# A change to a kernel

A Trainium2 kernel in Tile for eight cores. Each change is traced through the code before it is run; then its result is given, and at the end why.

## The inputs

From the reference program:

~~~python
kernel_name = 'mk_flamingo_gated_d1_seqx_r8_0825c8'
~~~

The reference program's inputs, by name, type and shape, before any split over the cores:

~~~text
x: bfloat16 [16, 64, 256]
ctx_1024: bfloat16 [16, 64, 128]
g_xattn: bfloat16 [1]
g_ffn: bfloat16 [1]
L0_xattn_Wq: bfloat16 [256, 2048]
L0_xattn_Wk: bfloat16 [128, 2048]
L0_xattn_Wv: bfloat16 [128, 2048]
L0_xattn_Wo: bfloat16 [2048, 256]
L0_xattn_gq: bfloat16 [128]
L0_xattn_gk: bfloat16 [128]
L0_ffn_ln1_w: bfloat16 [256]
L0_ffn_ln2_w: bfloat16 [256]
L0_ffn_wq: bfloat16 [256, 2048]
L0_ffn_wk: bfloat16 [256, 2048]
L0_ffn_wv: bfloat16 [256, 2048]
L0_ffn_wo: bfloat16 [2048, 256]
L0_ffn_gate_w: bfloat16 [16, 256]
L0_ffn_eg_w: bfloat16 [16, 176, 256]
L0_ffn_eu_w: bfloat16 [16, 176, 256]
L0_ffn_ed_w: bfloat16 [16, 256, 176]
L0_ffn_sg_w: bfloat16 [352, 256]
L0_ffn_su_w: bfloat16 [352, 256]
L0_ffn_sd_w: bfloat16 [256, 352]
~~~

## The kernel

This version passes the check below.

~~~python
import numpy as np
import concourse.bass as bass
from concourse import mybir
BF = mybir.dt.bfloat16
F32 = mybir.dt.float32
ACT = mybir.ActivationFunctionType
ALU = mybir.AluOpType
AX = mybir.AxisListType
ET = mybir.EngineType
R8 = ("core_a", "core_b", "hbm")
def input_shard_spec():
    return {
        "x": (R8, None, None),
        "ctx_1024": (R8, None, None),
        "L0_ffn_eg_w": (R8, None, None),
        "L0_ffn_eu_w": (R8, None, None),
        "L0_ffn_ed_w": (R8, None, None),
    }
def kernel(tc, ins, outs):
    nc = tc.nc
    with (
        tc.sbuf_pool(name="w", bufs=1) as W,
        tc.sbuf_pool(name="a", bufs=1) as A,
        tc.sbuf_pool(name="d", bufs=3) as D,
        tc.sbuf_pool(name="m", bufs=4) as M,
        tc.psum_pool(name="pp", bufs=4) as PP,
        tc.psum_pool(name="ps", bufs=2) as PS,
        tc.psum_pool(name="po", bufs=1) as PO,
        tc.psum_pool(name="pt", bufs=1) as PT,
        tc.manual_schedule(engines={ET.PE, ET.SP, ET.Activation, ET.DVE, ET.Pool}),
    ):
        body(tc, nc, ins, outs, W, A, D, M, PP, PS, PO, PT)
def body(tc, nc, ins, outs, W, A, D, M, PP, PS, PO, PT):
    out = outs[0]
    groups = [list(range(8))]
    GR = [(0, 8), (8, 12), (12, 16)]
    nc.scalar.preload_act_table_set("natural_log_exp_and_others")
    ident = A.tile([128, 128], BF, name="ident")
    nc.gpsimd.memset(ident[:], 0.0)
    nc.gpsimd.affine_select(out=ident[:], in_=ident[:], pattern=[[-1, 128]], compare_op=ALU.not_equal,
                            fill=1.0, base=0, channel_multiplier=1)
    ones = A.tile([128, 64], BF, name="ones")
    nc.vector.memset(ones[:], 1.0)
    eps = A.tile([128, 4], F32, name="eps")
    for i, v in enumerate((1e-5, 1e-11, 128e-5, 1e-6)):
        nc.vector.memset(eps[:, i:i + 1], v)
    xt = A.tile([128, 256], BF, name="xt")
    nc.sync.dma_start(out=xt[:], in_=ins["x"].rearrange("b s c -> (b s) c"))
    ctx = A.tile([128, 128], BF, name="ctx")
    nc.sync.dma_start(out=ctx[:], in_=ins["ctx_1024"].rearrange("b s c -> (b s) c"))
    parn = A.tile([6, 128], BF, name="parn")
    nc.gpsimd.dma_start(out=parn[0:1, :], in_=ins["L0_xattn_gq"].rearrange("(o p) -> o p", o=1))
    nc.gpsimd.dma_start(out=parn[1:2, :], in_=ins["L0_xattn_gk"].rearrange("(o p) -> o p", o=1))
    nc.gpsimd.dma_start(out=parn[2:4, :], in_=ins["L0_ffn_ln1_w"].rearrange("(k p) -> k p", p=128))
    nc.gpsimd.dma_start(out=parn[4:6, :], in_=ins["L0_ffn_ln2_w"].rearrange("(k p) -> k p", p=128))
    gg = A.tile([128, 2], F32, name="gg")
    nc.gpsimd.dma_start(out=gg[:, 0:1], in_=ins["g_xattn"].rearrange("(o p) -> o p", o=1).broadcast_to([128, 1]))
    nc.gpsimd.dma_start(out=gg[:, 1:2], in_=ins["g_ffn"].rearrange("(o p) -> o p", o=1).broadcast_to([128, 1]))
    def load_n(name, parts, kk):
        ts = []
        w = 2048 // parts
        v = ins[name].rearrange("(k p) n -> p k n", p=128)
        for i in range(parts):
            t = W.tile([128, kk, w], BF, name=f"{name}_{i}")
            nc.sync.dma_start(out=t[:], in_=v[:, :, i * w:(i + 1) * w])
            ts.append(t)
        return ts
    def load_o(name):
        ts = []
        v = ins[name].rearrange("(h p) n -> p h n", p=128)
        for i in range(2):
            t = W.tile([128, 8, 256], BF, name=f"{name}_{i}")
            nc.sync.dma_start(out=t[:], in_=v[:, i * 8:(i + 1) * 8, :])
            ts.append(t)
        return ts
    Wk = load_n("L0_xattn_Wk", 2, 1)
    Wq = load_n("L0_xattn_Wq", 4, 2)
    Wv = load_n("L0_xattn_Wv", 2, 1)
    Wo = load_o("L0_xattn_Wo")
    egn = W.tile([128, 2, 3, 256], BF, name="egn")
    edn = W.tile([128, 2, 384], BF, name="edn")
    mf = np.where(np.tril(np.ones((64, 64))) > 0, 0.0, -1e9).astype(np.float32)
    mtab = nc.inline_tensor(np.concatenate([mf, mf], 0))
    mask = A.tile([128, 64], BF, name="mask")
    nc.gpsimd.dma_start(out=mask[:], in_=mtab[:, :])
    gate = A.tile([16, 256], BF, name="gate")
    nc.gpsimd.dma_start(out=gate[:], in_=ins["L0_ffn_gate_w"][:, :])
    pid = nc.gpsimd.partition_id()
    for m, (e, s) in enumerate((("L0_ffn_eg_w", "L0_ffn_sg_w"), ("L0_ffn_eu_w", "L0_ffn_su_w"))):
        nc.sync.dma_start(out=egn[:, m, 0:2, :], in_=ins[e][:, 0:128, :].rearrange("e p d -> p e d"))
        nc.gpsimd.dma_start(out=egn[96:128, m, 2, :], in_=ins[s][bass.ds(pid * 32, 32), :])
        for x in range(2):
            nc.sync.dma_start(out=egn[x * 48:(x + 1) * 48, m, 2, :], in_=ins[e][x, 128:176, :])
    edv = ins["L0_ffn_ed_w"].rearrange("e (k p) i -> p e k i", p=128)
    for x in range(2):
        nc.sync.dma_start(out=edn[:, :, x * 128:(x + 1) * 128], in_=edv[:, x, :, 0:128])
        nc.sync.dma_start(out=edn[:, :, 256 + x * 48:256 + (x + 1) * 48], in_=edv[:, x, :, 128:176])
    nc.gpsimd.dma_start(out=edn[:, :, 352:384],
                        in_=ins["L0_ffn_sd_w"][:, bass.ds(pid * 32, 32)].rearrange("(k p) i -> p k i", p=128))
    wq_k = [None] * 4
    for i in range(2):
        for j, nm in enumerate(("L0_ffn_wq", "L0_ffn_wk")):
            t = W.tile([128, 2, 1024], BF, name=f"{nm}{i}")
            last_qk = nc.sync.dma_start(out=t[:], in_=ins[nm].rearrange("(k p) n -> p k n", p=128)[:, :, i * 1024:(i + 1) * 1024])
            wq_k[j * 2 + i] = t
    wq, wk = wq_k[0:2], wq_k[2:4]
    wv = load_n("L0_ffn_wv", 2, 2)
    sgn = W.tile([96, 2, 256], BF, name="sgn")
    nc.sync.dma_start(out=sgn[:, 0, :], in_=ins["L0_ffn_sg_w"][256:352, :])
    nc.sync.dma_start(out=sgn[:, 1, :], in_=ins["L0_ffn_su_w"][256:352, :])
    sdn = W.tile([128, 2, 96], BF, name="sdn")
    nc.sync.dma_start(out=sdn[:], in_=ins["L0_ffn_sd_w"][:, 256:352].rearrange("(k p) i -> p k i", p=128))
    wo = load_o("L0_ffn_wo")
    tg = A.tile([128, 2], F32, name="tg")
    t_e = A.tile([128, 2], F32, name="t_e")
    t_s = A.tile([128, 2], F32, name="t_s")
    def tanh_act():
        nc.scalar.activation(t_e[:], gg[:], ACT.Abs)
        nc.scalar.activation(t_e[:], t_e[:], ACT.Exp, scale=-2.0)
        nc.scalar.activation(t_s[:], gg[:], ACT.Sign)
    def tanh_dve():
        nc.vector.tensor_scalar(out=tg[:], in0=t_e[:], scalar1=1.0, scalar2=None, op0=ALU.add)
        nc.vector.reciprocal(tg[:], tg[:])
        nc.vector.tensor_scalar(out=t_e[:], in0=t_e[:], scalar1=-1.0, scalar2=1.0, op0=ALU.mult, op1=ALU.add)
        nc.vector.tensor_mul(tg[:], tg[:], t_e[:])
        nc.vector.tensor_mul(tg[:], tg[:], t_s[:])
    tpb = PT.tile([128, 2, 512], BF, name="tpb")
    turn = [0]
    def tp_tile(n, w):
        turn[0] ^= 1
        return tpb[:, turn[0], 0:n * w].rearrange("p (n w) -> p n w", n=n)
    def warm(n, rows=128):
        w = PP.tile([128, 512], F32, name="warm", tag="mm")
        for _ in range(n):
            nc.tensor.matmul(w[0:64, :], lhsT=ones[:], rhs=ones[:, 0:1].broadcast_to([128, 512]),
                             start=True, stop=True)
    def copy(eng, out, in_):
        if eng == "a":
            nc.scalar.copy(out, in_)
        else:
            nc.vector.tensor_copy(out, in_)
    def stats(src, key):
        st = A.tile([128, 6], F32, name=f"st{key}")
        mv = A.tile([128, 2], F32, name=f"mv{key}")
        nc.vector.bn_stats(st[:], src)
        nc.vector.bn_aggr(mv[:], st[:])
        return mv
    def rsqrt(src, scale, bias, key, n=1):
        r = A.tile([128, n], F32, name=f"rs{key}")
        nc.scalar.activation(r[:], src, ACT.Ln, scale=scale, bias=bias)
        nc.scalar.activation(r[:], r[:], ACT.Exp, scale=-0.5)
        return r
    def transpose2(src, key, par=None, wcol=0):
        ps = tp_tile(2, 128)
        for k in range(2):
            nc.tensor.transpose(ps[:, k, :], src[:, k * 128:(k + 1) * 128], ident[:])
        dst = A.tile([128, 2, 128], BF, name=f"T{key}")
        if par is None:
            nc.vector.tensor_copy(dst[:], ps)
        else:
            nc.vector.tensor_scalar(out=dst[:, 0, :], in0=ps[:, 0, :], scalar1=par[:, wcol:wcol + 1],
                                    scalar2=None, op0=ALU.mult)
            nc.scalar.activation(dst[:, 1, :], ps[:, 1, :], ACT.Copy, scale=par[:, wcol + 1:wcol + 2])
        return dst
    warm(8)
    mv0 = stats(xt[:], "0")
    rs0 = rsqrt(mv0[:, 1:2], 1.0, eps[:, 0:1], "0")
    h0 = A.tile([128, 256], BF, name="h0")
    nc.vector.tensor_scalar(out=h0[:], in0=xt[:], scalar1=mv0[:, 0:1], scalar2=rs0[:, 0:1],
                            op0=ALU.subtract, op1=ALU.mult)
    ctp = tp_tile(1, 128)
    nc.tensor.transpose(ctp[:, 0, :], ctx[:], ident[:])
    ctxT = A.tile([128, 1, 128], BF, name="ctxT")
    nc.scalar.copy(ctxT[:], ctp)
    h0T = transpose2(h0, "0")
    kT = A.tile([128, 16, 128], BF, name="kT")
    ksq = A.tile([128, 16, 128], BF, name="ksq")
    par = A.tile([128, 6], F32, name="par")
    gqk = A.tile([128, 1], F32, name="gqk")
    for g in range(4):
        ps = PP.tile([128, 4, 128], F32, name="ps", tag="mm")
        for j in range(4):
            h = g * 4 + j
            nc.tensor.matmul(ps[:, j, :], lhsT=Wk[h // 8][:, 0, (h % 8) * 128:(h % 8 + 1) * 128], rhs=ctxT[:, 0, :],
                             start=True, stop=True)
        if g == 0:
            parp = tp_tile(1, 6)
            nc.tensor.transpose(parp[:, 0, :], parn[:], ident[0:6, 0:6])
            nc.vector.tensor_copy(par[:], parp[:, 0, :])
            nc.vector.tensor_mul(gqk[:], par[:, 0:1], par[:, 1:2])
        nc.scalar.activation(ksq[:, g * 4:g * 4 + 4, :], ps[:], ACT.Square)
        nc.vector.tensor_scalar(out=kT[:, g * 4:g * 4 + 4, :], in0=ps[:], scalar1=gqk[:, 0:1], scalar2=None,
                                op0=ALU.mult)
    def proj_T(w, hT, dst, g, eng, sq=None, sqe=None):
        ps = PP.tile([128, 4, 128], F32, name="ps", tag="mm")
        for j in range(4):
            h = g * 4 + j
            per = 16 // len(w)
            for k in range(2):
                nc.tensor.matmul(ps[:, j, :], lhsT=w[h // per][:, k, (h % per) * 128:(h % per + 1) * 128],
                                 rhs=hT[:, k, :], start=(k == 0), stop=(k == 1))
        d = dst[:, g * 4:g * 4 + 4, :]
        copy(eng, d, ps[:])
        if sq is not None:
            sqe.tensor_mul(sq[:, g * 4:g * 4 + 4, :], d, d)
    def proj_V(wsrc, aT, kk, dst, g, engs):
        for b in range(2):
            ps = PP.tile([128, 4, 128], F32, name="ps", tag="mm")
            for k in range(kk):
                for p in range(2):
                    w = wsrc[g][:, k, :].rearrange("p (h t d) -> p t h d", t=2, d=128)[:, p, :, :]
                    nc.tensor.matmul(ps[p * 64:(p + 1) * 64, :, :], lhsT=aT[:, k, b * 64:(b + 1) * 64], rhs=w,
                                     start=(k == 0), stop=(k == kk - 1), skip_group_check=True)
            copy(engs[b], dst[:, b, g * 4:(g + 1) * 4, :], ps[:])
    def scores(qT, kTt, gr, masked):
        h0_, h1_ = gr
        n = h1_ - h0_
        s = PS.tile([128, n, 64], F32, name="s", tag="s")
        if masked:
            for b in range(2):
                nc.tensor.matmul(s[b * 64:(b + 1) * 64, :, :], lhsT=ident[:, b * 64:(b + 1) * 64],
                                 rhs=mask[:].unsqueeze(1).broadcast_to([128, n, 64]), start=True, stop=False,
                                 skip_group_check=True)
        for j in range(n):
            h = h0_ + j
            for b in range(2):
                nc.tensor.matmul(s[b * 64:(b + 1) * 64, j, :], lhsT=qT[:, h, b * 64:(b + 1) * 64],
                                 rhs=kTt[:, h, b * 64:(b + 1) * 64], start=not masked, stop=True,
                                 skip_group_check=True)
        return s
    def p_transpose(P, gr, eng):
        n = (gr[1] - gr[0]) // 2
        pt = tp_tile(n, 128)
        for j in range(n):
            nc.tensor.transpose(pt[:, j, :], P[:, 2 * j:2 * j + 2, :], ident[:])
        pts = D.tile([128, n, 128], BF, name="pts", tag="pts")
        copy(eng, pts[:], pt)
        return pts
    def pv(gr, pts, V, oT):
        n = (gr[1] - gr[0]) // 2
        opp = [PP.tile([128, n, 128], F32, name=f"ops{p}", tag="mm") for p in range(2)]
        for hp in range(n):
            for b in range(2):
                for p in range(2):
                    nc.tensor.matmul(opp[p][:, hp, b * 64:(b + 1) * 64],
                                     lhsT=V[p * 64:(p + 1) * 64, b, gr[0] // 2 + hp, :],
                                     rhs=pts[p * 64:(p + 1) * 64, hp, b * 64:(b + 1) * 64],
                                     start=True, stop=True)
        oTv = oT[:, gr[0]:gr[1], :].rearrange("p (h t) q -> p t h q", t=2)
        nc.vector.tensor_copy(oTv[:, 0, :, :], opp[0][:])
        nc.scalar.copy(oTv[:, 1, :, :], opp[1][:])
    def oproj(oT, wo_t, o_ps, gr):
        for h in range(*gr):
            nc.tensor.matmul(o_ps[:], lhsT=oT[:, h, :], rhs=wo_t[h // 8][:, h % 8, :], start=(h == 0), stop=(h == 15))
    def bc(t, n):
        return t[:].unsqueeze(2).broadcast_to([128, n, 64])
    def exp_sum(S, scale, n):
        P = D.tile([128, n, 64], BF, name="P", tag="P")
        nc.scalar.activation(P[:], S[:], ACT.Exp, scale=scale)
        sm = D.tile([128, n], F32, name="sm", tag="sm")
        nc.vector.tensor_reduce(out=sm[:], in_=P[:], axis=AX.X, op=ALU.add)
        nc.vector.reciprocal(sm[:], sm[:])
        return P, sm
    def norm(eng, P, sm, n):
        Pn = D.tile([128, n, 64], BF, name="Pn", tag="Pn")
        eng.tensor_mul(Pn[:], P[:], bc(sm, n))
        return Pn
    def attn_out(Ps, V, oT, o_ps, wo_t, engs):
        pts = []
        for i, gr in enumerate(GR):
            pts.append(p_transpose(Ps[i], gr, engs[i]))
            if i >= 1:
                oproj(oT, wo_t, o_ps, GR[i - 1])
            pv(gr, pts[i], V, oT)
        oproj(oT, wo_t, o_ps, GR[-1])
    qT = A.tile([128, 16, 128], BF, name="qT")
    qsq = A.tile([128, 16, 128], BF, name="qsq")
    Rk = A.tile([128, 16, 64], F32, name="Rk")
    rq = A.tile([128, 16], F32, name="rq")
    def rk_make(g):
        ps = PS.tile([128, 8, 64], F32, name="rkp", tag="s")
        for b in range(2):
            nc.tensor.matmul(ps[b * 64:(b + 1) * 64, :, :], lhsT=ones[:, 0:64],
                             rhs=ksq[:, g * 8:(g + 1) * 8, b * 64:(b + 1) * 64], start=True, stop=True,
                             skip_group_check=True)
        nc.scalar.activation(Rk[:, g * 8:(g + 1) * 8, :], ps[:], ACT.Ln, scale=1.0 / 128, bias=eps[:, 0:1])
        nc.scalar.activation(Rk[:, g * 8:(g + 1) * 8, :], Rk[:, g * 8:(g + 1) * 8, :], ACT.Exp, scale=-0.5)
    def rq_make(gr):
        sqp = PO.tile([128, gr[1] - gr[0]], F32, name="sqp", tag="o")
        for h in range(*gr):
            nc.tensor.matmul(sqp[:, h - gr[0]:h - gr[0] + 1], lhsT=qsq[:, h, :], rhs=ones[:, 0:1], start=True, stop=True)
        r = rq[:, gr[0]:gr[1]]
        nc.scalar.activation(r, sqp[:], ACT.Ln, scale=1.0, bias=eps[:, 2:3])
        nc.scalar.activation(r, r, ACT.Exp, scale=-0.5)
    def soft0_a(gr, s):
        n = gr[1] - gr[0]
        S = D.tile([128, n, 64], F32, name="S", tag="S")
        nc.vector.tensor_mul(S[:], s[:], Rk[:, gr[0]:gr[1], :])
        mx = D.tile([128, n], F32, name="mx", tag="mx")
        nc.vector.reduce_max(mx[:], S[:], axis=AX.X)
        nc.vector.tensor_sub(S[:], S[:], bc(mx, n))
        return S
    def soft0_b(gr, S, eng):
        n = gr[1] - gr[0]
        eng.tensor_mul(S[:], S[:], rq[:, gr[0]:gr[1]].unsqueeze(2).broadcast_to([128, n, 64]))
        return exp_sum(S, 1.0, n)
    V0 = A.tile([128, 2, 8, 128], BF, name="V0")
    proj_T(Wq, h0T, qT, 0, "a", qsq, nc.gpsimd)
    rk_make(0)
    proj_T(Wq, h0T, qT, 1, "d", qsq, nc.gpsimd)
    s0 = scores(qT, kT, GR[0], False)
    S0 = soft0_a(GR[0], s0)
    proj_T(Wq, h0T, qT, 2, "a", qsq, nc.gpsimd)
    rk_make(1)
    rq_make((0, 8))
    s1 = scores(qT, kT, GR[1], False)
    S1 = soft0_a(GR[1], s1)
    proj_T(Wq, h0T, qT, 3, "a", qsq, nc.vector)
    s2 = scores(qT, kT, GR[2], False)
    tanh_act()
    proj_V(Wv, ctxT, 1, V0, 0, "aa")
    rq_make((8, 16))
    P0, m0 = soft0_b(GR[0], S0, nc.gpsimd)
    S2 = soft0_a(GR[2], s2)
    Pn0 = norm(nc.gpsimd, P0, m0, 8)
    P1, m1 = soft0_b(GR[1], S1, nc.vector)
    proj_V(Wv, ctxT, 1, V0, 1, "aa")
    P2, m2 = soft0_b(GR[2], S2, nc.gpsimd)
    Pn1 = norm(nc.vector, P1, m1, 4)
    Pn2 = norm(nc.vector, P2, m2, 4)
    tanh_dve()
    own = [W.tile([128, 768], BF, name=f"own{c}") for c in range(3)]
    gT = W.tile([128, 2, 16], BF, name="gT")
    def own_t(c):
        ps = PP.tile([128, 6, 128], BF, name="tpe", tag="mm")
        for m in range(2):
            for k in range(2):
                nc.tensor.transpose(ps[:, m * 2 + k, :], egn[:, m, c, k * 128:(k + 1) * 128], ident[:])
        for k in range(2):
            nc.tensor.transpose(ps[:, 4 + k, :], edn[:, k, c * 128:(c + 1) * 128], ident[:])
        copy("a", own[c][:].rearrange("p (a j) -> p a j", a=6), ps[:])
    o0 = PO.tile([128, 256], F32, name="o0", tag="o")
    oT = A.tile([128, 16, 128], BF, name="oT0")
    attn_out([Pn0, Pn1, Pn2], V0, oT, o0, Wo, "aaa")
    x1 = A.tile([128, 256], F32, name="x1")
    nc.vector.scalar_tensor_tensor(out=x1[:], in0=o0[:], scalar=tg[:, 0:1], in1=xt[:], op0=ALU.mult, op1=ALU.add)
    mv1 = stats(x1[:], "1")
    c1 = rsqrt(mv1[:, 1:2], 1.0 + 1e-6, eps[:, 1:2], "c1")
    h1 = A.tile([128, 256], BF, name="h1")
    nc.vector.tensor_scalar(out=h1[:], in0=x1[:], scalar1=mv1[:, 0:1], scalar2=c1[:, 0:1],
                            op0=ALU.subtract, op1=ALU.mult)
    own_t(0)
    own_t(1)
    h1T = transpose2(h1, "1", par, 2)
    rs1 = rsqrt(mv1[:, 1:2], 1.0, eps[:, 0:1], "1")
    hid = A.tile([128, 256], F32, name="hid")
    nc.gpsimd.tensor_scalar(out=hid[:], in0=x1[:], scalar1=mv1[:, 0:1], scalar2=rs1[:, 0:1],
                            op0=ALU.subtract, op1=ALU.mult)
    q2 = A.tile([128, 16, 128], BF, name="q2")
    k2 = A.tile([128, 16, 128], BF, name="k2")
    sc = float(1.0 / np.sqrt(128.0))
    def soft1(gr, s):
        n = gr[1] - gr[0]
        S = D.tile([128, n, 64], F32, name="S", tag="S")
        mx = D.tile([128, n], F32, name="mx", tag="mx")
        nc.vector.reduce_max(mx[:], s[:], axis=AX.X)
        nc.vector.tensor_sub(S[:], s[:], bc(mx, n))
        return S
    V2 = A.tile([128, 2, 8, 128], BF, name="V2")
    proj_T(wq, h1T, q2, 0, "a")
    proj_T(wk, h1T, k2, 0, "d")
    proj_T(wq, h1T, q2, 1, "a")
    proj_T(wk, h1T, k2, 1, "d")
    proj_T(wq, h1T, q2, 2, "a")
    s0 = scores(q2, k2, GR[0], True)
    proj_T(wk, h1T, k2, 2, "a")
    S0 = soft1(GR[0], s0)
    proj_T(wq, h1T, q2, 3, "a")
    P0, m0 = exp_sum(S0, sc, 8)
    s1 = scores(q2, k2, GR[1], True)
    proj_T(wk, h1T, k2, 3, "a")
    S1 = soft1(GR[1], s1)
    s2 = scores(q2, k2, GR[2], True)
    proj_V(wv, h1T, 2, V2, 0, "aa")
    P1, m1 = exp_sum(S1, sc, 4)
    S2 = soft1(GR[2], s2)
    proj_V(wv, h1T, 2, V2, 1, "aa")
    P2, m2 = exp_sum(S2, sc, 4)
    own_t(2)
    gps = PP.tile([128, 2, 16], BF, name="tpg", tag="mm")
    for k in range(2):
        nc.tensor.transpose(gps[:, k, :], gate[:, k * 128:(k + 1) * 128], ident[0:16, 0:16])
    copy("a", gT[:], gps[:])
    wall = [W.tile([128, 8, 768], BF, name=f"wall{c}") for c in range(3)]
    cwx = A.tile([128, 8, 128], BF, name="cwx")
    nc.gpsimd.memset(cwx[:, :, 96:128], 1.0)
    with tc.collective(replica_groups=groups, shared_outs=[w[:] for w in wall], sems=3) as cc:
        incs = []
        for c in range(3):
            incs.append(cc.remote_dma_broadcast_einops(wall[c][:], own[c][:], remote_sem=cc.sems[c],
                                                       repeat="R p f -> S p R f"))
            if c == 0:
                tc.add_manual_dep(cc.last_trigger.ins, last_qk.ins.name,
                                  mybir.DependencyInfo(mybir.DependencyClass.Sync, mybir.DependencyReason.DATA),
                                  reason="weights of the attention go first")
        for c in range(3):
            cc.wait_inc(cc.sems[c], incs[c], acquire=[wall[c][:]])
    Pn0 = norm(nc.gpsimd, P0, m0, 8)
    Pn1 = norm(nc.vector, P1, m1, 4)
    Pn2 = norm(nc.vector, P2, m2, 4)
    sgT = W.tile([128, 2, 2, 96], BF, name="sgT")
    sdT = W.tile([96, 2, 128], BF, name="sdT")
    def shared_t():
        ps = PP.tile([128, 6, 128], BF, name="tps", tag="mm")
        for m in range(2):
            for k in range(2):
                nc.tensor.transpose(ps[:, m * 2 + k, 0:96], sgn[:, m, k * 128:(k + 1) * 128], ident[0:96, 0:96])
        for k in range(2):
            nc.tensor.transpose(ps[0:96, 4 + k, :], sdn[:, k, :], ident[:])
        copy("a", sgT[:].rearrange("p m k j -> p (m k) j"), ps[:, 0:4, 0:96])
        copy("a", sdT[:], ps[0:96, 4:6, :])
    shared_t()
    o1 = PO.tile([128, 256], F32, name="o1", tag="o")
    oT = A.tile([128, 16, 128], BF, name="oT1")
    attn_out([Pn0, Pn1, Pn2], V2, oT, o1, wo, "aaa")
    x2 = A.tile([128, 256], F32, name="x2")
    nc.vector.tensor_add(x2[:], o1[:], hid[:])
    junk = A.tile([128, 256], F32, name="junk")
    ss2 = A.tile([128, 1], F32, name="ss2")
    nc.scalar.activation(junk[:], x2[:], ACT.Square, accum_out=ss2[:])
    r2 = rsqrt(ss2[:], 1.0 / 256, eps[:, 3:4], "r2")
    nc.scalar.preload_act_table_set("silu_and_others")
    t = A.tile([128, 256], BF, name="t")
    nc.vector.tensor_scalar(out=t[:], in0=x2[:], scalar1=r2[:, 0:1], scalar2=None, op0=ALU.mult)
    warm(6)
    tT = transpose2(t, "t", par, 4)
    lg = PS.tile([128, 16], F32, name="lg", tag="s")
    for k in range(2):
        nc.tensor.matmul(lg[:], lhsT=tT[:, k, :], rhs=gT[:, k, :], start=(k == 0), stop=(k == 1))
    cw = A.tile([128, 16], BF, name="cw")
    base = A.tile([128, 256], F32, name="base")
    def router():
        top = A.tile([128, 8], F32, name="top")
        nc.vector.max(top[:], lg[:])
        lx = A.tile([128, 16], F32, name="lx")
        nc.vector.tensor_scalar(out=lx[:], in0=lg[:], scalar1=top[:, 0:1], scalar2=None, op0=ALU.subtract)
        th = A.tile([128, 16], F32, name="th")
        nc.scalar.activation(th[:], lx[:], ACT.Tanh, scale=0.5)
        mk = A.tile([128, 16], F32, name="mk")
        nc.vector.tensor_scalar(out=mk[:], in0=lg[:], scalar1=top[:, 5:6], scalar2=None, op0=ALU.is_ge)
        den = A.tile([128, 16], F32, name="den")
        nc.vector.tensor_scalar(out=den[:], in0=th[:], scalar1=-1.0, scalar2=1.0, op0=ALU.mult, op1=ALU.add)
        nc.vector.reciprocal(den[:], den[:])
        ex = A.tile([128, 16], F32, name="ex")
        nc.vector.scalar_tensor_tensor(out=ex[:], in0=th[:], scalar=1.0, in1=mk[:], op0=ALU.add, op1=ALU.mult)
        nc.vector.tensor_mul(ex[:], ex[:], den[:])
        es = A.tile([128, 1], F32, name="es")
        nc.vector.tensor_reduce(out=es[:], in_=ex[:], axis=AX.X, op=ALU.add)
        nc.vector.reciprocal(es[:], es[:])
        nc.vector.tensor_scalar(out=cw[:], in0=ex[:], scalar1=es[:, 0:1], scalar2=None, op0=ALU.mult)
        nc.gpsimd.tensor_copy(cwx[:, :, 0:96].rearrange("p r (e j) -> p r e j", e=2),
                              cw[:].rearrange("p (r e) -> p r e", e=2).unsqueeze(3).broadcast_to([128, 8, 2, 48]))
    mo = PO.tile([128, 256], F32, name="mo", tag="o")
    parts = [[None]] + [[(c, r) for r in range(q * 4, q * 4 + 4)] for c in range(3) for q in range(2)]
    state = {}
    def gu(i):
        part = parts[i]
        rows = 96 if part[0] is None else 128
        n = len(part)
        gp = PP.tile([128, 4, 128], F32, name="gp", tag="mm")
        up = PP.tile([128, 4, 128], F32, name="up", tag="mm")
        for m, dst in ((0, gp), (1, up)):
            for j, rc in enumerate(part):
                for k in range(2):
                    l = sgT[:, m, k, :] if rc is None else \
                        wall[rc[0]][:, rc[1], m * 256 + k * 128:m * 256 + (k + 1) * 128]
                    nc.tensor.matmul(dst[0:rows, j, :], lhsT=l, rhs=tT[:, k, :], start=(k == 0), stop=(k == 1))
        si = M.tile([128, 4, 128], BF, name="si", tag="si")
        nc.scalar.activation(si[0:rows, 0:n, :], gp[0:rows, 0:n, :], ACT.Silu)
        hh = M.tile([128, 4, 128], BF, name="hh", tag="hh")
        nc.vector.tensor_mul(hh[0:rows, 0:n, :], up[0:rows, 0:n, :], si[0:rows, 0:n, :])
        state[i] = hh
    def cwm(i):
        part = parts[i]
        if part[0] is None:
            return
        cp = PS.tile([128, 4, 128], F32, name="cp", tag="s")
        for j, (c, r) in enumerate(part):
            l = cwx[:, r, :] if c == 2 else cw[:, 2 * r + c:2 * r + c + 1].broadcast_to([128, 128])
            nc.tensor.matmul(cp[:, j, :], lhsT=l, rhs=ident[:], start=True, stop=True)
        cs = M.tile([128, 4, 128], BF, name="cs", tag="cs")
        nc.scalar.copy(cs[:], cp[:])
        hh = state[i]
        nc.vector.tensor_mul(hh[:], hh[:], cs[:])
    def down(i):
        for j, rc in enumerate(parts[i]):
            if rc is None:
                l, r_ = state[i][0:96, 0, :], sdT[:].rearrange("p k j -> p (k j)")
            else:
                l, r_ = state[i][:, j, :], wall[rc[0]][:, rc[1], 512:768]
            nc.tensor.matmul(mo[:], lhsT=l, rhs=r_, start=(i == 0), stop=(i == len(parts) - 1 and j == 3),
                             skip_group_check=True)
    n = len(parts)
    gu(0)
    router()
    gu(1)
    gu(2)
    nc.vector.scalar_tensor_tensor(out=base[:], in0=x2[:], scalar=tg[:, 1:2], in1=x1[:], op0=ALU.mult, op1=ALU.add)
    cwm(1)
    down(0)
    for i in range(3, n):
        gu(i)
        cwm(i - 1)
        down(i - 2)
    cwm(n - 1)
    for i in range(n - 2, n):
        down(i)
    fin = A.tile([128, 256], BF, name="fin")
    nc.vector.scalar_tensor_tensor(out=fin[:], in0=mo[:], scalar=tg[:, 1:2], in1=base[:], op0=ALU.mult, op1=ALU.add)
    every = A.tile([128, 8, 256], BF, name="every")
    with tc.collective(replica_groups=groups, shared_outs=[every[:]], sems=1, stream="fin") as cc:
        (recv,) = cc.sems
        inc = cc.remote_dma_broadcast_einops(every[:], fin[:], remote_sem=recv, repeat="R p f -> S p R f")
        cc.wait_inc(recv, inc, acquire=[every[:]])
    nc.sync.dma_start(out=out.rearrange("(r b) s c -> (b s) r c", r=8), in_=every[:])
~~~

## The check

Each version is built for the chip and then run in the instruction-level simulator with its race detector on. The run must end, and the outputs must be finite and agree with the reference within bounds. A version can fail by a data race, a semaphore race, a deadlock, NaN or inf, wrong values, a read of memory that it has not written, or a refusal by the build. The simulator fills memory that was never written with NaN and refuses most reads of bytes that still belong to an earlier tile. Tile gives a tile its slot at its first write; tiles of one tag take their slots in the order in which the code first writes them, while other ready work may be reordered; a deadlock over slots is found when the kernel is built.

## Change 1, to the kernel above

~~~diff
--- before.py
+++ after.py
@@ -33,8 +33,7 @@
 def body(tc, nc, ins, outs, W, A, D, M, PP, PS, PO, PT):
     out = outs[0]
     groups = [list(range(8))]
-    GR = [(0, 8), (8, 12), (12, 16)]
-    nc.scalar.preload_act_table_set("natural_log_exp_and_others")
+    GR = [(0, 4), (4, 8), (8, 12), (12, 16)]
     ident = A.tile([128, 128], BF, name="ident")
     nc.gpsimd.memset(ident[:], 0.0)
     nc.gpsimd.affine_select(out=ident[:], in_=ident[:], pattern=[[-1, 128]], compare_op=ALU.not_equal,
@@ -47,12 +46,14 @@
     xt = A.tile([128, 256], BF, name="xt")
     nc.sync.dma_start(out=xt[:], in_=ins["x"].rearrange("b s c -> (b s) c"))
     ctx = A.tile([128, 128], BF, name="ctx")
-    nc.sync.dma_start(out=ctx[:], in_=ins["ctx_1024"].rearrange("b s c -> (b s) c"))
-    parn = A.tile([6, 128], BF, name="parn")
-    nc.gpsimd.dma_start(out=parn[0:1, :], in_=ins["L0_xattn_gq"].rearrange("(o p) -> o p", o=1))
-    nc.gpsimd.dma_start(out=parn[1:2, :], in_=ins["L0_xattn_gk"].rearrange("(o p) -> o p", o=1))
-    nc.gpsimd.dma_start(out=parn[2:4, :], in_=ins["L0_ffn_ln1_w"].rearrange("(k p) -> k p", p=128))
-    nc.gpsimd.dma_start(out=parn[4:6, :], in_=ins["L0_ffn_ln2_w"].rearrange("(k p) -> k p", p=128))
+    nc.scalar.dma_start(out=ctx[:], in_=ins["ctx_1024"].rearrange("b s c -> (b s) c"))
+    gqn = A.tile([2, 128], BF, name="gqn")
+    nc.scalar.dma_start(out=gqn[0:1, :], in_=ins["L0_xattn_gq"].rearrange("(o p) -> o p", o=1))
+    nc.scalar.dma_start(out=gqn[1:2, :], in_=ins["L0_xattn_gk"].rearrange("(o p) -> o p", o=1))
+    nc.scalar.preload_act_table_set("natural_log_exp_and_others")
+    parn = A.tile([4, 128], BF, name="parn")
+    nc.gpsimd.dma_start(out=parn[0:2, :], in_=ins["L0_ffn_ln1_w"].rearrange("(k p) -> k p", p=128))
+    nc.gpsimd.dma_start(out=parn[2:4, :], in_=ins["L0_ffn_ln2_w"].rearrange("(k p) -> k p", p=128))
     gg = A.tile([128, 2], F32, name="gg")
     nc.gpsimd.dma_start(out=gg[:, 0:1], in_=ins["g_xattn"].rearrange("(o p) -> o p", o=1).broadcast_to([128, 1]))
     nc.gpsimd.dma_start(out=gg[:, 1:2], in_=ins["g_ffn"].rearrange("(o p) -> o p", o=1).broadcast_to([128, 1]))
@@ -124,10 +125,10 @@
         nc.vector.tensor_scalar(out=t_e[:], in0=t_e[:], scalar1=-1.0, scalar2=1.0, op0=ALU.mult, op1=ALU.add)
         nc.vector.tensor_mul(tg[:], tg[:], t_e[:])
         nc.vector.tensor_mul(tg[:], tg[:], t_s[:])
-    tpb = PT.tile([128, 2, 512], BF, name="tpb")
+    tpb = PT.tile([128, 4, 256], BF, name="tpb")
     turn = [0]
     def tp_tile(n, w):
-        turn[0] ^= 1
+        turn[0] = (turn[0] + 1) % 4
         return tpb[:, turn[0], 0:n * w].rearrange("p (n w) -> p n w", n=n)
     def warm(n, rows=128):
         w = PP.tile([128, 512], F32, name="warm", tag="mm")
@@ -150,7 +151,7 @@
         nc.scalar.activation(r[:], src, ACT.Ln, scale=scale, bias=bias)
         nc.scalar.activation(r[:], r[:], ACT.Exp, scale=-0.5)
         return r
-    def transpose2(src, key, par=None, wcol=0):
+    def transpose2(src, key, par=None, wcol=0, both=False):
         ps = tp_tile(2, 128)
         for k in range(2):
             nc.tensor.transpose(ps[:, k, :], src[:, k * 128:(k + 1) * 128], ident[:])
@@ -160,37 +161,42 @@
         else:
             nc.vector.tensor_scalar(out=dst[:, 0, :], in0=ps[:, 0, :], scalar1=par[:, wcol:wcol + 1],
                                     scalar2=None, op0=ALU.mult)
-            nc.scalar.activation(dst[:, 1, :], ps[:, 1, :], ACT.Copy, scale=par[:, wcol + 1:wcol + 2])
+            if both:
+                nc.vector.tensor_scalar(out=dst[:, 1, :], in0=ps[:, 1, :], scalar1=par[:, wcol + 1:wcol + 2],
+                                        scalar2=None, op0=ALU.mult)
+            else:
+                nc.scalar.activation(dst[:, 1, :], ps[:, 1, :], ACT.Copy, scale=par[:, wcol + 1:wcol + 2])
         return dst
-    warm(8)
+    warm(9)
     mv0 = stats(xt[:], "0")
     rs0 = rsqrt(mv0[:, 1:2], 1.0, eps[:, 0:1], "0")
     h0 = A.tile([128, 256], BF, name="h0")
-    nc.vector.tensor_scalar(out=h0[:], in0=xt[:], scalar1=mv0[:, 0:1], scalar2=rs0[:, 0:1],
-                            op0=ALU.subtract, op1=ALU.mult)
     ctp = tp_tile(1, 128)
     nc.tensor.transpose(ctp[:, 0, :], ctx[:], ident[:])
     ctxT = A.tile([128, 1, 128], BF, name="ctxT")
     nc.scalar.copy(ctxT[:], ctp)
-    h0T = transpose2(h0, "0")
+    nc.vector.tensor_scalar(out=h0[:], in0=xt[:], scalar1=mv0[:, 0:1], scalar2=rs0[:, 0:1],
+                            op0=ALU.subtract, op1=ALU.mult)
+    gqp = tp_tile(1, 2)
+    nc.tensor.transpose(gqp[:, 0, :], gqn[:], ident[0:2, 0:2])
+    gqf = A.tile([128, 2], F32, name="gqf")
+    gqk = A.tile([128, 1], F32, name="gqk")
+    nc.vector.tensor_copy(gqf[:], gqp[:, 0, :])
+    nc.vector.tensor_mul(gqk[:], gqf[:, 0:1], gqf[:, 1:2])
+    warm(2)
     kT = A.tile([128, 16, 128], BF, name="kT")
     ksq = A.tile([128, 16, 128], BF, name="ksq")
-    par = A.tile([128, 6], F32, name="par")
-    gqk = A.tile([128, 1], F32, name="gqk")
     for g in range(4):
         ps = PP.tile([128, 4, 128], F32, name="ps", tag="mm")
         for j in range(4):
             h = g * 4 + j
             nc.tensor.matmul(ps[:, j, :], lhsT=Wk[h // 8][:, 0, (h % 8) * 128:(h % 8 + 1) * 128], rhs=ctxT[:, 0, :],
                              start=True, stop=True)
-        if g == 0:
-            parp = tp_tile(1, 6)
-            nc.tensor.transpose(parp[:, 0, :], parn[:], ident[0:6, 0:6])
-            nc.vector.tensor_copy(par[:], parp[:, 0, :])
-            nc.vector.tensor_mul(gqk[:], par[:, 0:1], par[:, 1:2])
         nc.scalar.activation(ksq[:, g * 4:g * 4 + 4, :], ps[:], ACT.Square)
         nc.vector.tensor_scalar(out=kT[:, g * 4:g * 4 + 4, :], in0=ps[:], scalar1=gqk[:, 0:1], scalar2=None,
                                 op0=ALU.mult)
+        if g == 0:
+            h0T = transpose2(h0, "0")
     def proj_T(w, hT, dst, g, eng, sq=None, sqe=None):
         ps = PP.tile([128, 4, 128], F32, name="ps", tag="mm")
         for j in range(4):
@@ -266,13 +272,17 @@
         eng.tensor_mul(Pn[:], P[:], bc(sm, n))
         return Pn
     def attn_out(Ps, V, oT, o_ps, wo_t, engs):
-        pts = []
-        for i, gr in enumerate(GR):
-            pts.append(p_transpose(Ps[i], gr, engs[i]))
-            if i >= 1:
-                oproj(oT, wo_t, o_ps, GR[i - 1])
-            pv(gr, pts[i], V, oT)
-        oproj(oT, wo_t, o_ps, GR[-1])
+        pts = [p_transpose(Ps[i], GR[i], engs[i]) for i in range(2)]
+        pv(GR[0], pts[0], V, oT)
+        pts.append(p_transpose(Ps[2], GR[2], engs[2]))
+        pv(GR[1], pts[1], V, oT)
+        oproj(oT, wo_t, o_ps, GR[0])
+        pts.append(p_transpose(Ps[3], GR[3], engs[3]))
+        pv(GR[2], pts[2], V, oT)
+        oproj(oT, wo_t, o_ps, GR[1])
+        pv(GR[3], pts[3], V, oT)
+        oproj(oT, wo_t, o_ps, GR[2])
+        oproj(oT, wo_t, o_ps, GR[3])
     qT = A.tile([128, 16, 128], BF, name="qT")
     qsq = A.tile([128, 16, 128], BF, name="qsq")
     Rk = A.tile([128, 16, 64], F32, name="Rk")
@@ -302,32 +312,48 @@
         return S
     def soft0_b(gr, S, eng):
         n = gr[1] - gr[0]
-        eng.tensor_mul(S[:], S[:], rq[:, gr[0]:gr[1]].unsqueeze(2).broadcast_to([128, n, 64]))
-        return exp_sum(S, 1.0, n)
+        if eng is not None:
+            eng.tensor_mul(S[:], S[:], rq[:, gr[0]:gr[1]].unsqueeze(2).broadcast_to([128, n, 64]))
+            return exp_sum(S, 1.0, n)
+        P = D.tile([128, n, 64], BF, name="P", tag="P")
+        sm = D.tile([128, n], F32, name="sm", tag="sm")
+        for j in range(n):
+            nc.scalar.activation(P[:, j, :], S[:, j, :], ACT.Exp, scale=rq[:, gr[0] + j:gr[0] + j + 1],
+                                 accum_out=sm[:, j:j + 1])
+        nc.vector.reciprocal(sm[:], sm[:])
+        return P, sm
     V0 = A.tile([128, 2, 8, 128], BF, name="V0")
-    proj_T(Wq, h0T, qT, 0, "a", qsq, nc.gpsimd)
+    par = A.tile([128, 4], F32, name="par")
     rk_make(0)
+    proj_T(Wq, h0T, qT, 0, "d", qsq, nc.gpsimd)
+    rk_make(1)
     proj_T(Wq, h0T, qT, 1, "d", qsq, nc.gpsimd)
     s0 = scores(qT, kT, GR[0], False)
     S0 = soft0_a(GR[0], s0)
     proj_T(Wq, h0T, qT, 2, "a", qsq, nc.gpsimd)
-    rk_make(1)
-    rq_make((0, 8))
     s1 = scores(qT, kT, GR[1], False)
     S1 = soft0_a(GR[1], s1)
+    proj_V(Wv, ctxT, 1, V0, 0, "aa")
+    rq_make((0, 8))
     proj_T(Wq, h0T, qT, 3, "a", qsq, nc.vector)
     s2 = scores(qT, kT, GR[2], False)
+    P0, m0 = soft0_b(GR[0], S0, nc.gpsimd)
+    P1, m1 = soft0_b(GR[1], S1, nc.gpsimd)
+    S2 = soft0_a(GR[2], s2)
+    s3 = scores(qT, kT, GR[3], False)
+    rq_make((8, 16))
+    proj_V(Wv, ctxT, 1, V0, 1, "da")
+    P2, m2 = soft0_b(GR[2], S2, None)
+    S3 = soft0_a(GR[3], s3)
+    Pn0 = norm(nc.gpsimd, P0, m0, 4)
+    Pn1 = norm(nc.gpsimd, P1, m1, 4)
+    Pn2 = norm(nc.vector, P2, m2, 4)
+    P3, m3 = soft0_b(GR[3], S3, None)
     tanh_act()
-    proj_V(Wv, ctxT, 1, V0, 0, "aa")
-    rq_make((8, 16))
-    P0, m0 = soft0_b(GR[0], S0, nc.gpsimd)
-    S2 = soft0_a(GR[2], s2)
-    Pn0 = norm(nc.gpsimd, P0, m0, 8)
-    P1, m1 = soft0_b(GR[1], S1, nc.vector)
-    proj_V(Wv, ctxT, 1, V0, 1, "aa")
-    P2, m2 = soft0_b(GR[2], S2, nc.gpsimd)
-    Pn1 = norm(nc.vector, P1, m1, 4)
-    Pn2 = norm(nc.vector, P2, m2, 4)
+    Pn3 = norm(nc.vector, P3, m3, 4)
+    parp = tp_tile(1, 4)
+    nc.tensor.transpose(parp[:, 0, :], parn[:], ident[0:4, 0:4])
+    nc.vector.tensor_copy(par[:], parp[:, 0, :])
     tanh_dve()
     own = [W.tile([128, 768], BF, name=f"own{c}") for c in range(3)]
     gT = W.tile([128, 2, 16], BF, name="gT")
@@ -338,10 +364,10 @@
                 nc.tensor.transpose(ps[:, m * 2 + k, :], egn[:, m, c, k * 128:(k + 1) * 128], ident[:])
         for k in range(2):
             nc.tensor.transpose(ps[:, 4 + k, :], edn[:, k, c * 128:(c + 1) * 128], ident[:])
-        copy("a", own[c][:].rearrange("p (a j) -> p a j", a=6), ps[:])
+        return lambda: copy("a", own[c][:].rearrange("p (a j) -> p a j", a=6), ps[:])
     o0 = PO.tile([128, 256], F32, name="o0", tag="o")
     oT = A.tile([128, 16, 128], BF, name="oT0")
-    attn_out([Pn0, Pn1, Pn2], V0, oT, o0, Wo, "aaa")
+    attn_out([Pn0, Pn1, Pn2, Pn3], V0, oT, o0, Wo, "aaaa")
     x1 = A.tile([128, 256], F32, name="x1")
     nc.vector.scalar_tensor_tensor(out=x1[:], in0=o0[:], scalar=tg[:, 0:1], in1=xt[:], op0=ALU.mult, op1=ALU.add)
     mv1 = stats(x1[:], "1")
@@ -349,10 +375,12 @@
     h1 = A.tile([128, 256], BF, name="h1")
     nc.vector.tensor_scalar(out=h1[:], in0=x1[:], scalar1=mv1[:, 0:1], scalar2=c1[:, 0:1],
                             op0=ALU.subtract, op1=ALU.mult)
-    own_t(0)
-    own_t(1)
-    h1T = transpose2(h1, "1", par, 2)
+    ev = [own_t(0), own_t(1)]
+    warm(2)
+    h1T = transpose2(h1, "1", par, 0)
+    ev[0]()
     rs1 = rsqrt(mv1[:, 1:2], 1.0, eps[:, 0:1], "1")
+    warm(1)
     hid = A.tile([128, 256], F32, name="hid")
     nc.gpsimd.tensor_scalar(out=hid[:], in0=x1[:], scalar1=mv1[:, 0:1], scalar2=rs1[:, 0:1],
                             op0=ALU.subtract, op1=ALU.mult)
@@ -371,22 +399,26 @@
     proj_T(wk, h1T, k2, 0, "d")
     proj_T(wq, h1T, q2, 1, "a")
     proj_T(wk, h1T, k2, 1, "d")
+    s0 = scores(q2, k2, GR[0], True)
     proj_T(wq, h1T, q2, 2, "a")
-    s0 = scores(q2, k2, GR[0], True)
+    S0 = soft1(GR[0], s0)
+    s1 = scores(q2, k2, GR[1], True)
     proj_T(wk, h1T, k2, 2, "a")
-    S0 = soft1(GR[0], s0)
+    P0, m0 = exp_sum(S0, sc, 4)
+    S1 = soft1(GR[1], s1)
     proj_T(wq, h1T, q2, 3, "a")
-    P0, m0 = exp_sum(S0, sc, 8)
-    s1 = scores(q2, k2, GR[1], True)
+    s2 = scores(q2, k2, GR[2], True)
     proj_T(wk, h1T, k2, 3, "a")
-    S1 = soft1(GR[1], s1)
-    s2 = scores(q2, k2, GR[2], True)
-    proj_V(wv, h1T, 2, V2, 0, "aa")
     P1, m1 = exp_sum(S1, sc, 4)
     S2 = soft1(GR[2], s2)
+    proj_V(wv, h1T, 2, V2, 0, "aa")
+    s3 = scores(q2, k2, GR[3], True)
+    P2, m2 = exp_sum(S2, sc, 4)
+    S3 = soft1(GR[3], s3)
     proj_V(wv, h1T, 2, V2, 1, "aa")
-    P2, m2 = exp_sum(S2, sc, 4)
-    own_t(2)
+    P3, m3 = exp_sum(S3, sc, 4)
+    ev[1]()
+    own_t(2)()
     gps = PP.tile([128, 2, 16], BF, name="tpg", tag="mm")
     for k in range(2):
         nc.tensor.transpose(gps[:, k, :], gate[:, k * 128:(k + 1) * 128], ident[0:16, 0:16])
@@ -394,6 +426,10 @@
     wall = [W.tile([128, 8, 768], BF, name=f"wall{c}") for c in range(3)]
     cwx = A.tile([128, 8, 128], BF, name="cwx")
     nc.gpsimd.memset(cwx[:, :, 96:128], 1.0)
+    Pn0 = norm(nc.gpsimd, P0, m0, 4)
+    Pn1 = norm(nc.gpsimd, P1, m1, 4)
+    Pn2 = norm(nc.vector, P2, m2, 4)
+    Pn3 = norm(nc.vector, P3, m3, 4)
     with tc.collective(replica_groups=groups, shared_outs=[w[:] for w in wall], sems=3) as cc:
         incs = []
         for c in range(3):
@@ -405,9 +441,6 @@
                                   reason="weights of the attention go first")
         for c in range(3):
             cc.wait_inc(cc.sems[c], incs[c], acquire=[wall[c][:]])
-    Pn0 = norm(nc.gpsimd, P0, m0, 8)
-    Pn1 = norm(nc.vector, P1, m1, 4)
-    Pn2 = norm(nc.vector, P2, m2, 4)
     sgT = W.tile([128, 2, 2, 96], BF, name="sgT")
     sdT = W.tile([96, 2, 128], BF, name="sdT")
     def shared_t():
@@ -422,7 +455,7 @@
     shared_t()
     o1 = PO.tile([128, 256], F32, name="o1", tag="o")
     oT = A.tile([128, 16, 128], BF, name="oT1")
-    attn_out([Pn0, Pn1, Pn2], V2, oT, o1, wo, "aaa")
+    attn_out([Pn0, Pn1, Pn2, Pn3], V2, oT, o1, wo, "aaaa")
     x2 = A.tile([128, 256], F32, name="x2")
     nc.vector.tensor_add(x2[:], o1[:], hid[:])
     junk = A.tile([128, 256], F32, name="junk")
@@ -432,8 +465,8 @@
     nc.scalar.preload_act_table_set("silu_and_others")
     t = A.tile([128, 256], BF, name="t")
     nc.vector.tensor_scalar(out=t[:], in0=x2[:], scalar1=r2[:, 0:1], scalar2=None, op0=ALU.mult)
-    warm(6)
-    tT = transpose2(t, "t", par, 4)
+    warm(3)
+    tT = transpose2(t, "t", par, 2, True)
     lg = PS.tile([128, 16], F32, name="lg", tag="s")
     for k in range(2):
         nc.tensor.matmul(lg[:], lhsT=tT[:, k, :], rhs=gT[:, k, :], start=(k == 0), stop=(k == 1))
~~~

### Trace

1. The diff, in order.
 - `GR` becomes four groups of four heads.
 - The table preload moves. `ctx` and a new `gqn` [2,128] load on the scalar queue, and `parn` shrinks to [4,128].
 - `tpb` becomes [128,4,256] BF and `turn` counts modulo 4.
 - `transpose2` gains `both`. The warm counts and the `h0`/`ctxT` order change, and `gqp`, `gqf` are new.
 - `h0T` moves into trip g == 0.
 - `attn_out` is written for four groups. `soft0_b` gains an ACT form with `accum_out`.
 - Attention 0 is reordered. `par` [128,4] is now made after `Pn3`, from `parp = tp_tile(1, 4)`.
 - `own_t` returns its evacuation as a lambda, and `ev` holds two.
 - Attention 1 gets four groups, and its norms move before the collective.
 - The last `transpose2` uses columns 2 and 3.

2. `gqn` and `parn`. Rows 0 and 1 of `gqn` are written by two DMAs before `nc.tensor.transpose(gqp[:, 0, :], gqn[:], ident[0:2, 0:2])`. `gqf` is written by DVE from `gqp`, and `gqk` from `gqf`, before the first `kT` write. `parn` rows 0:2 hold ln1 and 2:4 hold ln2, which matches `wcol` 0 and 2. Every byte has a writer under its own name.

3. `tpb` size: 4 × 256 × 2 = 2048 bytes, one bank, as 2 × 512 × 2 was. The widest user is 2 × 128 = 256 columns, so each fits its quarter. Turns: `ctp` 1, `gqp` 2, `h0T` 3, `parp` 0, then `pts0` 1, `pts1` 2, `pts2` 3, `pts3` 0. Consecutive users have disjoint columns but share one bank. The Trainium skill's PSUM page says two engines on one bank and quadrant collide even at disjoint columns. Tile orders such pairs within a tensor, so each transpose into `tpb` waits for earlier ACT and DVE reads of it. This closes the race and adds edges.

4. Does the ACT softmax read anything unwritten? For `n` = 4, j = 0..3, each trip writes `P[:, j, :]` and `sm[:, j:j+1]`. All four columns are written before `nc.vector.reciprocal(sm[:], sm[:])`. `rq_make((8, 16))` precedes `soft0_b(GR[2], S2, None)`, so columns 8 to 15 of `rq` exist. The scale is a [128,1] F32 operand, legal on ScalarE. `rq` is positive, so the maximum subtracted before scaling remains the maximum.

5. PS tag "s", two slots: rkp0, rkp1, s0, s1, s2, s3. `s2` needs s0 free, and its reader `soft0_a(GR[0], s0)` is earlier. `s3` needs s1 free, and `soft0_a(GR[1], s1)` is earlier. In attention 1 the same holds: `soft1(GR[0], s0)` precedes `s2`, and `soft1(GR[1], s1)` precedes `s3`. No cycle arises.

6. PP tag "mm", four slots, around `ev`. `own_t(0)` and `own_t(1)` take two, `warm(2)` and `warm(1)` two more. `ev[0]()` is issued before the first `proj_T(wq...)`, so one slot returns, and the warm tiles end with their matmuls. `own_t(1)` stays live until `ev[1]()`. Slots come from a free pool, so three slots serve the projections, each evacuated in its own call. `proj_V` takes one per `b`; `pv` takes two.

7. Pool D, three slots per tag and now four tiles per attention. S3 needs S0 released: its last reader, the Exp in `soft0_b(GR[0], S0, nc.gpsimd)`, is earlier. P3 and m3 need P0 and m0: their reader `norm(nc.gpsimd, P0, m0, 4)` is earlier. `pts3` needs `pts0`, read by `pv(GR[0], ...)`, which precedes `p_transpose(Ps[3], ...)`. These close.

8. `Pn`, three slots. `Pn0`, `Pn1` and `Pn2` fill them. `Pn3 = norm(nc.vector, P3, m3, 4)` first writes the fourth tile on DVE. It needs `Pn0` released, and its readers are the transposes in `p_transpose(Ps[0], GR[0], engs[0])`, issued on PE inside `attn_out`, after the norm. So DVE holds `Pn3` until PE has transposed `Pn0`. Can PE get there?

9. The PE queue between: `nc.tensor.transpose(parp[:, 0, :], parn[:], ident[0:4, 0:4])` writes quarter 0 of `tpb`; it needs only the `parn` DMA and earlier reads. Next on PE come two transposes of `Pn0` into quarter 1 of the same bank. By step 3 these wait for `nc.vector.tensor_copy(par[:], parp[:, 0, :])`, a DVE read of that bank. That copy stands on DVE after `Pn3`.

10. The cycle is `Pn3` norm (DVE) → release of `Pn0` → transposes of `Pn0` (PE) → `par` copy (DVE) → behind `Pn3` norm in DVE's order. Would another order break it? If DVE took the `par` copy before `Pn3`, everything would proceed. The kernel names DVE and PE in `tc.manual_schedule(engines={...})`, and its code places `warm` calls and copies by position, which reads as program order per engine. With that order the cycle holds on every run. The printed lines do not show how manual scheduling treats a slot-blocked instruction.

11. The same test in attention 1. `Pn3` on DVE again waits for the transposes of `Pn0`. Between them PE has only `shared_t`, evacuated on ACT by `copy("a", ...)`. The last DVE read of `tpb` is from `h1T`, earlier on DVE. `Pn0` itself is made on Pool before the collective. No DVE instruction behind `Pn3` is needed by those transposes, so this one closes. The cycle belongs to the moved `par` block.

12. `attn_out` accumulation: `oproj` visits heads 0:4, 4:8, 8:12, 12:16 in order, with `start=(h == 0)` and `stop=(h == 15)`. `pv` precedes each group's `oproj`. The result is complete and correctly grouped.

13. Weighing. Operands, shapes, banks and accumulation close. The one fault found is the wait cycle of `Pn3`, the `Pn0` transposes and the `par` copy. It rests on DVE keeping code order and on the bank-wide ordering of `tpb`; a scheduler free to hoist the `par` copy would escape it. The forecast is a deadlock over the `Pn` slots, found at build.

Verdict before the run: it deadlocks (chance of passing: 30 in 100).

### Result

The version deadlocked.

~~~text
concourse.bass_interp.DeadlockException: Deadlock detected!
Tile Pn_466 (needed by I-467, InstTensorTensor from kernel.py::272) is waiting for a slot of tag 'Pn' (without tag= or offset=, a tile's tag is its name) of pool 'd' (bufs=3); all of that tag's slots are held by Pn_450, Pn_452, Pn_454.
If the tiles on a line above must be live at the same time, raise bufs= for their tag or give some of them another tag.
Core 0, ins I-469, InstTensorCopy from kernel.py::356 deadlocked waiting for instruction I-467, InstTensorTensor from kernel.py::272 to start in instruction I-469
Core 0, ins I-470, InstTensorScalarPtr from kernel.py::123 deadlocked waiting for instruction I-469, InstTensorCopy from kernel.py::356 to start in instruction I-470
Core 0, ins I-471, InstReciprocal from kernel.py::124 deadlocked waiting for instruction I-470, InstTensorScalarPtr from kernel.py::123 to complete in instruction I-471
Core 0, ins I-472, InstTensorScalarPtr from kernel.py::125 deadlocked waiting for instruction I-470, InstTensorScalarPtr from kernel.py::123 to complete in instruction I-472
Core 0, ins I-472, InstTensorScalarPtr from kernel.py::125 deadlocked waiting for instruction I-471, InstReciprocal from kernel.py::124 to start in instruction I-472
Core 0, ins I-473, InstTensorTensor from kernel.py::126 deadlocked waiting for instruction I-472, InstTensorScalarPtr from kernel.py::125 to complete in instruction I-473
Core 0, ins I-473, InstTensorTensor from kernel.py::126 deadlocked waiting for instruction I-471, InstReciprocal from kernel.py::124 to complete in instruction I-473
Core 0, ins I-474, InstTensorTensor from kernel.py::127 deadlocked waiting for instruction I-473, InstTensorTensor from kernel.py::126 to complete in instruction I-474
Core 0, ins I-481, InstMatmult from kernel.py::241 deadlocked waiting for instruction I-469, InstTensorCopy from kernel.py::356 to complete in instruction I-481
Core 0, ins I-482, InstMatmult from kernel.py:
~~~

## Trying a fix

Steps 8 to 10 found it: Pn_466, written by I-467, waits for a slot held by Pn_450, Pn_452 and Pn_454; the `par` copy I-469 waits for I-467, and I-481 waits for I-469. The copy must precede `Pn3` in DVE order.

~~~diff
--- before.py
+++ after.py
@@ -351,8 +351,8 @@
     P3, m3 = soft0_b(GR[3], S3, None)
     tanh_act()
-    Pn3 = norm(nc.vector, P3, m3, 4)
     parp = tp_tile(1, 4)
     nc.tensor.transpose(parp[:, 0, :], parn[:], ident[0:4, 0:4])
     nc.vector.tensor_copy(par[:], parp[:, 0, :])
+    Pn3 = norm(nc.vector, P3, m3, 4)
     tanh_dve()
     own = [W.tile([128, 768], BF, name=f"own{c}") for c in range(3)]
~~~

The `par` copy now needs only the `parn` load and earlier PE work, so the `Pn0` transposes can run and free the slot of `Pn3`. The turns of `tpb` and all slot counts stay. The risk is a fault hidden behind the first: in attention 1, P3 waits on ACT for `Pn0`'s norm on Pool, written later in the code, and `Pn3` waits for PE. Both chains appear to close, so a pass is the likelier outcome. Chance of passing: 86 in 100.

The patched version passed the check.

The pass confirms that the slot wait closes with the `par` block ahead of `Pn3`, at the build; it is no test on a chip. The patch cures the fault. `Pn3` gives up going ahead of that transpose and copy. "The copy must precede `Pn3`" is too strong: by the code, a fourth `Pn` slot should serve too. "Needs only the `parn` load and earlier PE work" omits `ident` and earlier reads of `tpb`.

## Why change 1 failed

The rule, stated by the message, is that a tile's first write waits while all slots of its tag are held. The pool is `tc.sbuf_pool(name="d", bufs=3)`.

In the kernel before the change `GR` has three groups, so in each attention three tiles fill three slots, and no `Pn` tile waits for a transpose that stands behind it in the code. There `par` was also copied in trip `g == 0`, before any `Pn`.

On a chip. The build stops while the instructions are being ordered, so no program exists and nothing reaches a chip.

The trace in hindsight. The trace's forecast was right, and steps 8 to 10 decided it. Step 7 holds as written for attention 0 only: in attention 1 `Pn0 = norm(nc.gpsimd, P0, m0, 4)` stands after `P3, m3 = exp_sum(S3, sc, 4)`, so the reader that frees `P0` and `m0` is later in the code there, on Pool. The step did not test that wait; the patched version passed with it in place and three slots, so it closes. Step 9 says that the `parn` transpose "needs only the `parn` DMA and earlier reads"; it reads `ident` too, which is written long before and takes no part in the circle.

Step 10 left open whether a slot-blocked instruction holds back later ones of its engine under `tc.manual_schedule`. The message settles it for this case: the copy waits for the blocked norm to start. It also supports step 3, since a PE instruction waits for that copy. Step 11, that attention 1 has no such circle, is borne out by the patched version, which keeps three slots. No second fault showed.

To carry over. When a change makes more tiles of one tag than the tag has slots, follow each tile over the count: find the engine that frees its slot, and check whether that engine waits for anything queued behind the blocked write, including through a PSUM bank that both engines share.
